# A change to a kernel

A Trainium2 kernel in raw Bass. Each change is traced through the code before it is run; then its result is given, and at the end why.

## The inputs

From the reference program:

~~~python
kernel_name = 'mk_gps_d2_gnn_r8_309ef2'
~~~

The reference program's inputs, by name, type and shape:

~~~text
x: float32 [1250, 1024]
src: int32 [20000]
dst: int32 [20000]
edge_type_2: int32 [20000]
L0_gnn_W: float32 [1024, 1024]
L0_gnn_b: float32 [1024]
L0_mix_W_qkv: float32 [1024, 3072]
L0_mix_gamma: float32 [1024]
L0_mix_beta: float32 [1024]
L0_mix_W_out: float32 [1024, 1024]
L0_mix_b_out: float32 [1024]
L0_ffn_w_gate: int32 [384, 1024]
L0_ffn_w_up: int32 [384, 1024]
L0_ffn_w_down: int32 [1024, 384]
L1_gnn_ln_weight: float32 [1024]
L1_gnn_W_rel: float32 [2, 1024, 286]
L1_gnn_W_root: float32 [1024, 286]
L1_gnn_conv_bias: float32 [286]
L1_gnn_wo_weight: float32 [286, 1024]
L1_mix_w_qkv: float32 [3072, 1024]
L1_mix_w_out: float32 [1024, 1024]
L1_mix_b_out: float32 [1024]
L1_ffn_Wg: float32 [1024, 8]
L1_ffn_W1: float32 [8, 1024, 256]
L1_ffn_b1: float32 [8, 256]
L1_ffn_W2: float32 [8, 256, 1024]
L1_ffn_b2: float32 [8, 1024]
~~~

## The kernel

This version passes the check below. Parts that the changes do not touch are left out, as marked.

~~~python
from contextlib import ExitStack
import numpy as np
import concourse.bass as bass
from concourse import mybir
F32 = mybir.dt.float32
F16 = mybir.dt.float16
I16 = mybir.dt.int16
I32 = mybir.dt.int32
U32 = mybir.dt.uint32
ALU = mybir.AluOpType
ACT = mybir.ActivationFunctionType
AX = mybir.AxisListType
NODES, DIM, EDGES = 1250, 1024, 20000
TN, NT = 125, 10
# ... lines 15 to 22 left out
NE, HE = 8, 256
# ... lines 24 to 28 left out
XS, WS, QS, VS, OS0 = 2.0**10, 2.0**8, 2.0**3, 2.0**6, 2.0**6
PS = QS * QS * DH**0.5
OS1, GS, AS, HS, YS = 2.0**4, 2.0**6, 2.0**6, 2.0**4, 2.0**4
SLOTS = [("mix0_qkv", PAIRS), ("mix0_out", 4), ("gnn0", 4), ("ffn_up", 3), ("ffn_down", 1),
         ("gnn1", 3), ("gnn1_out", 1), ("mix1_qkv", PAIRS), ("mix1_out", 4), ("moe", 2 * NE)]
ATT = 16 + 6 * NT
TILES = [("mix0", PAIRS * ATT), ("mix0_out", 4 * NT), ("gnn0", 4 * NT), ("agg0", 2 * NT), ("ffn_up", 18),
         ("ffn_down", 2 * NT), ("gnn1", 5 * NT), ("gnn1_out", 2 * NT), ("mix1", PAIRS * 18),
         ("mix1_out", 4 * NT), ("gate", 30), ("moe", 26 * NE - 6)]
TURNS = [("ln0", NT), ("lnO", NT), ("agg0", 2 * NT), ("ln1", NT), ("ln2", NT), ("gnn1", NT), ("tO", NT), ("ln3", NT)]
# ... lines 39 to 41 left out
        out[name] = at
        at += n
    return out
SLOT0, TILE0, TURN0 = firsts(SLOTS), firsts(TILES), firsts(TURNS)
Z0 = firsts([(n, NT) for n in ("ln0", "lnO", "agg0", "ln1", "ln2", "tO", "ln3")])
H0 = firsts([(n, NT) for n in ("ln0", "lnO", "ln1", "ln2", "gnn1", "tO", "ln3")])
# ... lines 48 to 55 stand in the diff
        return v if self.reg is None else self.reg * self.per + v
    def link(self, ins):
# ... lines 58 to 66 stand in the diff
        assert self.local == self.per, (self.local, self.per)
        self.base, self.local, self.reg = self.base + n * self.per, 0, None
def build_program(nc, A, out, upto="moe"):
    last = STAGES.index(upto)
    def on(stage):
        return STAGES.index(stage) <= last
    with ExitStack() as ctx:
        def region(name, size):
            t = ctx.enter_context(nc.sbuf_tensor(name, [128, size // 2], F16))
            def view(off, dt, *shape, parts=128):
                n = int(np.prod(shape)) * (4 if dt in (F32, I32, U32) else 2)
# ... lines 78 to 87 left out
        def sb(name, shape, dt):
            return ctx.enter_context(nc.sbuf_tensor(name, shape, dt))
        def sem(name):
            return ctx.enter_context(nc.semaphore(name))
# ... lines 92 to 156 left out
        b1t = R2(24000, F32, 2, NE)
        b2r = R2(24064, F32, DIM, parts=NE)
        scT = R2(28160, F32, NODES, parts=NE)
        wg_f = R2(33160, F32, KD, NE)
        wg_h, wg_l = R2(33416, F16, KD, NE), R2(33544, F16, KD, NE)
        gs = [R2(33672 + 320 * j, F32, NT, NE, parts=TN) for j in range(8)]
        g1 = [R2(36232 + 40 * j, F32, NT, parts=TN) for j in range(4)]
        gid = R2(36392, F32, NE, parts=TN)
        ident = sb("ident", [128, 128], F32)
        fold = sb("fold", [128, DH], F32)
        stats = sb("stats", [TN, 2, 2, 6], F32)
        mv = sb("mv", [TN, 2, 2], F32)
# ... lines 169 to 174 stand in the diff
        deg = sb("deg", [TN, 3, NT], F32)
        st_ids = sb("st_ids", [1, NST], F32)
        st_off = sb("st_off", [1, NST], F32)
        st_offi = sb("st_offi", [1, NST], I32)
        lnw = sb("lnw", [128, KD], F32)
        dens = sb("dens", [TN, 4], F32)
        kvs = sb("kvs", [128, 2, 130], F32)
# ... lines 182 to 187 left out
        const_ready = sem("const_ready")
# ... lines 189 to 197 left out
        st_ready = sem("st_ready")
# ... lines 199 to 204 left out
        dve_chain, act_chain, pool_chain = sem("dve_chain"), sem("act_chain"), sem("pool_chain")
# ... lines 206 to 232 left out
        b_free = sem("b_free")
        iota_ready, l_loaded, rn_ready, y_min = sem("iota_ready"), sem("l_loaded"), sem("rn_ready"), sem("y_min")
        y_exp = sem("y_exp")
        y_done = sem("y_done")
        e_min, e_exp, e_relu, k_done = sem("e_min"), sem("e_exp"), sem("e_relu"), sem("k_done")
# ... lines 238 to 243 stand in the diff
        DMAS = [0]
        for name, count in SLOTS:
            for _ in range(count):
                DMAS.append(DMAS[-1] + 1)
        def slot_dmas(n0, j, per=2):
            return (DMAS[n0 + 1] + (j * per if j is not None else 0)) * 16
        def load(eng, n, dst, src):
            if not isinstance(n, int) or n > 0:
                eng.wait_ge(w_split, n)
            eng.dma_start(dst, src).then_inc(w_loaded, 16)
        def one(ap):
            return ap.rearrange("a p n -> p (a n)")
        def turn_view(s, blocks=KD, parts=128, width=TN):
            if blocks <= 4:
                return pt[0:parts, s, 0, 0:blocks * width].rearrange("p (k n) -> p k n", n=width)
            return pt[0:parts, s, :, 0:4 * width].rearrange("p b (k n) -> p b k n", n=width)
        def nodes_of(t, i):
            return t[:, :, bass.ds(i * TN, TN)].rearrange("p (b k) n -> p b k n", b=2)
        def row(t, i):
            return t[:, bass.ds(i, 1)].rearrange("p a n -> p (a n)")
        def piped(make, copy, eng, chain=None, per=0):
            make(0, 0)
            with eng.Fori(0, NT // 2 - 1) as j:
                if chain:
                    chain.enter(j, per)
                for s in range(2):
                    make(j * 2 + (s + 1), 1 - s)
                    copy(j * 2 + s, s)
            if chain:
                chain.leave(NT // 2 - 1)
            make(NT - 1, 1)
            copy(NT - 2, 0)
            copy(NT - 1, 1)
# ... lines 277 to 298 stand in the diff
                if stage in NORM0:
                    act.wait_ge(st_ready, i + (NORM0[stage] + 1))
                act.wait_ge(turn_done, i + (r0 - 1))
                if stage == "ln2" and not (isinstance(i, int) and i < 2):
                    act.wait_ge(zx_added, i - 1)
                q = nc.scalar.activation(z[s][:, 0:DIM], row(src, i), ACT.Identity, bias=nbias[:, s],
                                         scale=rstd[:, s]) if stage in NORM0 else \
                    nc.scalar.activation(z[s][:, 0:DIM], row(src, i), ACT.Copy)
                q.then_inc(signal or z_ready, 1)
                if stage == "ln2":
                    act.wait_ge(z_ready, i + (Z0[stage] + 1))
                    nc.scalar.activation(bcast[0], z[s][:, 0:DIM], ACT.Square,
                                         accum_out=ssq[:, bass.ds(i, 1)]).then_inc(sq_done, 1)
            def copy(i, s):
                act.wait_ge(turn_done, i + (r0 + 1))
                nc.scalar.activation(nodes_of(hi, i), turn_view(s), ACT.Copy, scale=scale).then_inc(turn_hi, 1)
            piped(make, copy, act)
        def turn_pe(pe, stage):
            r0 = TURN0[stage]
            with pe.Fori(0, NT // 2) as j:
                for s in range(2):
                    pe.wait_ge(z_ready, j * 2 + (Z0[stage] + s + 1))
# ... lines 321 to 327 left out
        def wait_ring(pe, T):
            if not isinstance(T, int) or T >= 4:
                pe.wait_ge(evac, T - 3)
        def three(o, terms):
            n, first = len(terms), None
            for k, (ah, al, bh, bl) in enumerate(terms):
# ... lines 334 to 338 left out
        def gemm_nodes(pe, n, T, b, s, xh, xl, nk, width, chunks, kparts=None, begin=True):
            pe.wait_ge(w_split, n + 1)
            kp = kparts or [128] * nk
            Wh, Wl = (w[s][:, 0:nk * width * chunks].rearrange("p (k n) -> p k n", k=nk) for w in (wh, wl))
            for i in range(NT):
                for c in range(chunks):
                    t = i * chunks + c
                    wait_ring(pe, T + t)
                    cols, at = slice(c * width, (c + 1) * width), slice(i * TN, (i + 1) * TN)
                    x, m = three(ps[0:TN, (b + t) % 4, 0:width],
# ... lines 349 to 353 left out
        def gemm_features(pe, T, b, Wh, Wl, begin=False):
            for c, (off, w) in enumerate(CH):
# ... lines 356 to 361 left out
        def out_loop(eng, stage, tile_stage, body):
            n0, T0 = SLOT0[stage], TILE0[tile_stage]
            with eng.Fori(0, 2) as j:
                for s in range(2):
                    body(j * 2 + (n0 + s), j * (2 * NT) + (T0 + s * NT), (T0 + s * NT) % 4, s, j * 2 + s)
        def add_to_x(dve, T, b, i, cols, scale):
            dve.wait_ge(mm_done, T + 1)
            x = X[:, i, cols]
            nc.vector.scalar_tensor_tensor(x, ps[0:TN, b % 4, 0:x.shape[1]], scale, x,
                                           ALU.mult, ALU.add).then_inc(evac, 1)
        def whole_nodes(T, b, width, chunks, body):
# ... lines 373 to 395 left out
        def qkv0_act(act, p, T, s):
            for j in range(2):
                for c, (off, w) in enumerate(CH):
                    t = 3 * j + c
                    act.wait_ge(mm_done, T + (t + 1))
                    if t == 0 and not (isinstance(p, int) and p == 0):
                        act.wait_ge(shuffled, p * SHUF)
                    nc.scalar.activation(scr[2 * j][:, off:off + w], ps[:, t % 4, 0:w], ACT.Copy,
                                         scale=QS / (XS * WS)).then_inc(hi_done, 1)
            for i in range(NT):
                t = 6 + i
                act.wait_ge(mm_done, T + (t + 1))
                if i == 0 and not (isinstance(p, int) and p < 2):
                    act.wait_ge(p_used, p * 60 - 60)
                nc.scalar.activation(Vst[s][:, i, :, 0:DH],
                                     ps[0:TN, t % 4, 0:128].rearrange("p (h d) -> p h d", h=2), ACT.Copy,
                                     scale=VS / (XS * WS)).then_inc(hi_done, 1)
        def qkv0_dve(dve, p, T, s):
# ... lines 414 to 421 left out
            for i in range(NT):
                t = 6 + i
                dve.wait_ge(hi_done, T + (t + 1))
                nc.vector.scalar_tensor_tensor(
                    Vst[s][:, i, :, DH:128], ps[0:TN, t % 4, 0:128].rearrange("p (h d) -> p h d", h=2),
                    VS / (XS * WS), Vst[s][:, i, :, 0:DH], ALU.mult, ALU.subtract).then_inc(evac, 1)
        SHUF = 12 * 16
        def shuffle(eng, p, T, s):
            eng.wait_ge(evac, T + 6)
            if not (isinstance(p, int) and p < 2):
                eng.wait_ge(p_used, p * 60 - 60)
            for h in range(2):
                rows = slice(h * DH, (h + 1) * DH)
                for half in range(2):
                    to = slice(half * DH, (half + 1) * DH)
                    eng.dma_start(Kst[s][h][to], scr[2 + half][rows]).then_inc(shuffled, 16)
                    for j in range(2):
                        eng.dma_start(Qst[s][h][j][to], scr[j][rows]).then_inc(shuffled, 16)
        GROUPS = [(h, c) for h in range(2) for c in range(3)]
        SKEW = 2
        def attn_pe(pe, p, T, s):
            units = [(g, kb) for g in range(6) for kb in range(NT)]
# ... lines 444 to 496 left out
        def acc_act(act, p, g):
# ... lines 498 to 502 left out
            nc.scalar.activation(ot[h][:, off:off + w], pt[:, 0, g % 2, 0:w], ACT.Copy,
                                 scale=1.0 / (PS * VS)).then_inc(acc_out, 1)
        def fold_act(act, p, h):
            act.wait_ge(fold_done, p * 2 + (h + 1))
            nc.scalar.activation(
                O0[:, :, bass.ds(p * 128 + h * DH, DH)].rearrange("p (a b) d -> p a b d", a=2),
                pt[0:TN, 1, :, 0:5 * DH].rearrange("p a (b d) -> p a b d", d=DH), ACT.Copy).then_inc(fold_out, 1)
# ... lines 510 to 531 left out
        def pairs1(eng, first, second, chain=None, per=0):
# ... lines 533 to 584 left out
        def _(pe):
            pe.wait_ge(const_ready, 1)
# ... lines 587 to 598 left out
            if on("lnO"):
                pe.wait_ge(fold_out, HEADS)
                turn_pe(pe, "lnO")
                pe.wait_ge(turn_lo, TURN0["lnO"] + NT)
# ... lines 603 to 662 left out
            if on("ln2"):
                turn_pe(pe, "ln2")
                pe.wait_ge(turn_lo, TURN0["ln2"] + NT)
# ... lines 666 to 729 left out
            if on("moe"):
# ... lines 731 to 733 left out
                for i in range(NT):
                    at = slice(i * TN, (i + 1) * TN)
                    _, m = three(ps[0:TN, T % 4, i * NE:(i + 1) * NE],
# ... lines 737 to 740 left out
                for a in range(3):
                    t = TILE0["gate"] + 7 + a
                    wait_ring(pe, t)
                    for l in range(4 if a < 2 else 2):
                        m = nc.tensor.matmul(ps[0:NE, t % 4, l * TN:(l + 1) * TN], gs[5][:, 4 * a + l],
# ... lines 746 to 756 left out
        def _(act):
            for i in range(-1, NT):
                if i + 1 < NT:
                    s = (i + 1) % 2
                    act.wait_ge(st_ready, i + 2)
                    if i + 1 >= 2:
                        act.wait_ge(turn_done, i)
                    nc.scalar.activation(z[s][:, 0:DIM], xin[s], ACT.Identity, bias=nbias[:, s],
                                         scale=rstd[:, s]).then_inc(z_ready, 1)
                if i >= 0:
                    act.wait_ge(turn_done, i + 1)
                    nc.scalar.activation(nodes_of(XTh, i), turn_view(i % 2), ACT.Copy, scale=XS).then_inc(turn_hi, 1)
            if on("mix0"):
                mix0(act, qkv0_act, attn_act)
            if on("lnO"):
                norm_act(act, "lnO", OT0h, OS0, signal=z_normed)
            if on("agg0"):
                T0, r0 = TILE0["agg0"], TURN0["agg0"]
                with act.Fori(0, NT // 2) as j:
                    for s in range(2):
# ... lines 777 to 779 left out
                        nc.scalar.activation(ATh[s], t32, ACT.Copy).then_inc(at_hi, 1)
# ... lines 781 to 783 left out
            if on("ffn"):
                for u in range(9):
# ... lines 786 to 790 left out
                    nc.scalar.activation(sg[u % 2][:, 0:w], ps[:, T % 4, 0:w], ACT.Silu,
                                         scale=1.0 / (127.0 * XS)).then_inc(sg_ready, 1)
            if on("ln2"):
                norm_act(act, "ln2", XTh, XS)
            if on("gnn1"):
                T0 = TILE0["gnn1"] + NT
                for r in range(NREL):
                    for i in range(NT):
# ... lines 799 to 803 left out
                        nc.scalar.activation(Hh[r][:, i, 0:FF], ps[0:TN, T % 4, 0:FF], ACT.Copy,
                                             scale=rn[:, 1, i:i + 1]).then_inc(h_hi, 1)
                with act.Fori(0, NT // 2) as q:
                    for r in range(NREL):
                        act.wait_ge(c_loaded[r], q * 16 + 16)
                        act.wait_ge(mm_done, q * 4 + (TILE0["gnn1"] + 3 * NT + 2 * r - 2))
                        nc.scalar.activation(Bh[r], Bi[r], ACT.Copy).then_inc(c_hi, 1)
# ... lines 811 to 813 left out
                for i in range(NT):
                    act.wait_ge(turn_done, r0 + i + 1)
                    nc.scalar.activation(yTh[0:FB, :, i * TN:(i + 1) * TN], turn_view(i % 2, 3, FB), ACT.Copy,
                                         scale=YS).then_inc(turn_hi, 1)
            if on("mix1"):
                def soft(T, b, E, s, view):
                    e = s
                    act.wait_ge(mm_done, T + 1)
                    if not isinstance(E, int) or E >= 2:
                        act.wait_ge(k_done, E - 1)
                    nc.scalar.activation(view(er[e]), view(ps[:, b % 4, :]), ACT.Relu,
                                         scale=1.0 / (XS * WS)).then_inc(e_relu, 1)
                    act.wait_ge(evac, T + 1)
                    nc.scalar.activation(view(er[2 + e]), view(er[2 + e]), ACT.Exp).then_inc(e_exp, 1)
                pairs1(act, lambda p, T, b, s: soft_tiles(soft, p, T, b, s), lambda p, T, b, s: None)
            if on("mix1_out"):
                act.wait_ge(evac, TILE0["mix1_out"])
                norm_act(act, "tO", XTh, OS1, src=O1)
            if on("ln3"):
                norm_act(act, "ln3", XTh, XS)
# ... lines 834 to 856 stand in the diff
            ch.link(g.affine_select(out=ident[:, :], in_=ident[:, :], compare_op=ALU.not_equal, fill=1.0,
                                    base=0, pattern=[[-1, 128]], channel_multiplier=1))
            for b in (0, -DH):
                ch.link(g.affine_select(out=fold[:, :], in_=fold[:, :], compare_op=ALU.not_equal, fill=1.0,
                                        base=b, pattern=[[-1, DH]], channel_multiplier=1))
            ch.link(g.affine_select(out=lower, in_=lower, compare_op=ALU.is_gt, fill=0.0,
                                    base=0, pattern=[[1, 128]], channel_multiplier=-1))
            g.iota(key_ids, pattern=[[1, NB]], base=0, channel_multiplier=0, allow_small_or_imprecise_dtypes=True)
            ch.link(g.iota(st_ids[:, :], pattern=[[1, NST]], base=0, channel_multiplier=0,
# ... lines 866 to 871 stand in the diff
            def split(n, s, width, parts=128, scale=WS, dmas=None):
                if not isinstance(n, int) or n >= 2:
                    pool.wait_ge(slot_begun, n)
                if scale == 1.0:
                    pool.wait_ge(w_float, n - SLOT0["ffn_up"] + 1)
                else:
                    pool.wait_ge(w_loaded, DMAS[n + 1] * 16 if isinstance(n, int) else dmas)
                if width == KD * FF:
# ... lines 880 to 889 stand in the diff
                    ch.enter(j, 4)
                    for s in range(2):
                        split(j * 2 + (n0 + s), (n0 + s) % 2, width, dmas=j * 32 + DMAS[n0 + s + 1] * 16)
# ... lines 893 to 899 stand in the diff
            def add_bias(n, bias):
                pool.wait_ge(b_loaded, 16 * n)
                for i in range(NT):
                    if n == 3:
                        pool.wait_ge(xr_loaded[i], 16)
                    g.tensor_tensor(X[:, i], X[:, i], bias, ALU.add).then_inc(x_biased, 1)
            for i in range(NT):
                norm_scale(pool, ch, "ln0", i, i % 2)
# ... lines 908 to 911 left out
            for t in range(ET):
                g.indirect_dma_start(edges_d, bass.IndirectOffsetOnAxis(pos[:, t:t + 1], 0),
                                     rec[:, t, :], None).then_inc(e_moved, 16)
            if on("mix0"):
                split_loop(2, 6, 3072)
            if on("lnO"):
                split(8, 0, 2048)
                pool.wait_ge(b_loaded, 32)
                def affine(i, s):
                    v = z[s][:, 0:DIM]
# ... lines 922 to 928 stand in the diff
                    split(n, n % 2, 2048)
            if on("gnn0"):
                split_loop(12, 4, 2048)
            if on("build"):
                g.iota(iota_n, pattern=[[1, NODES]], base=0, channel_multiplier=0,
                       allow_small_or_imprecise_dtypes=True).then_inc(iota_ready, 1)
            if on("build"):
                pool.wait_ge(deg_ready, 1)
                ch.link(g.tensor_scalar(deg[:, 0], deg[:, 0], 1.0, None, ALU.add))
                g.tensor_tensor(deg[:, 0], deg[:, 0], halves[:, :], ALU.pow).then_inc(dis_ready, 1)
# ... lines 939 to 945 left out
            if on("ffn"):
                for n in range(16, 20):
                    split(n, n % 2, 2048 if n < 19 else 3072, scale=1.0)
            if on("ln2"):
                pool.wait_ge(l_loaded, 32)
                split(20, 0, KD * FF)
                def residual(i, s):
# ... lines 953 to 959 stand in the diff
                split(21, 1, KD * FF)
                split(22, 0, KD * FF)
                split(23, 1, 3072, FB)
            if on("mix1"):
                split_loop(24, 8, 3072)
# ... lines 965 to 971 left out
            if on("moe"):
                split_loop(36, 16, 2048)
        @block.sync
        def _(sp):
            for j, n in enumerate(("src", "dst", "edge_type_2")):
                sp.dma_start(ei[:, j], A[n].rearrange("(p t) -> p t", p=EP)).then_inc(e_loaded, 16)
            sp.dma_start(lnw[:, :], A["ln_weight"]).then_inc(l_loaded, 16)
            x_t = A["x"].rearrange("(t p) c -> t p c", p=TN)
            for i in range(NT):
# ... lines 981 to 983 left out
                if i == 1:
                    load(sp, 0, wst, A["w_mix0"][0])
            if last >= 0:
                load(sp, 1, wst, A["w_mix0"][1])
            if on("mix0"):
                load(sp, 2, wst, A["w_mix0"][2])
                shuffle(sp, 0, 0, 0)
                load(sp, 3, wst, A["w_mix0"][3])
                shuffle(sp, 1, 16, 1)
                with sp.Fori(1, 3) as j:
                    for s in range(2):
                        p = j * 2 + s
                        load(sp, p + 2, wst, one(A["w_mix0"][bass.ds(p + 2, 1)]))
                        shuffle(sp, p, p * ATT + (16 - ATT), s)
                if on("lnO"):
                    load(sp, 8, wst[:, 0:2048], A["w_out0"][0])
                shuffle(sp, 6, 16 + 5 * ATT, 0)
                shuffle(sp, 7, 16 + 6 * ATT, 1)
            if on("lnO"):
                sp.wait_ge(shuffled, SHUF * PAIRS)
                for j, n in enumerate(("L0_mix_gamma", "L0_mix_beta")):
                    sp.dma_start(bcast[j], A[n].unsqueeze(0).to_broadcast([TN, DIM])).then_inc(b_loaded, 16)
            if on("mix0_out"):
                for i in range(NT):
                    sp.wait_ge(turn_done, TURN0["lnO"] + i + 1)
                    sp.dma_start(X[:, i], x_t[i]).then_inc(xr_loaded[i], 16)
                sp.wait_ge(z_ready, Z0["lnO"] + NT)
                for j, n in enumerate(("L0_mix_b_out", "L0_gnn_b")):
                    sp.dma_start(bcast[j], A[n].unsqueeze(0).to_broadcast([TN, DIM])).then_inc(b_loaded, 16)
                    sp.wait_ge(b_loaded, 16 * (3 + j))
                for n in (9, 10, 11):
                    load(sp, n, wst[:, 0:2048], A["w_out0"][n - 8])
            if on("gnn0"):
                with sp.Fori(0, 4) as i:
                    load(sp, i + 12, wst[:, 0:2048], one(A["w_gnn0"][bass.ds(i, 1)]))
# ... lines 1019 to 1022 left out
            if on("ffn"):
                load(sp, 16, wsti[:, 0:2048], A["w_up0"][0])
# ... lines 1025 to 1027 left out
            if on("ffn"):
                for n in (17, 18):
                    load(sp, n, wsti[:, 0:2048], A["w_up0"][n - 16])
                load(sp, 19, wsti, A["w_down0"][0])
            if on("ln2"):
                load(sp, 20, wst[:, 0:KD * FF], A["w_gnn1"][0])
                sp.wait_ge(mm_done, TILE0["gnn1"])
                sp.dma_start(cbias, A["L1_gnn_conv_bias"].unsqueeze(0).to_broadcast([TN, FF])).then_inc(l_loaded, 16)
            if on("gnn1"):
                for n in (21, 22):
                    load(sp, n, wst[:, 0:KD * FF], A["w_gnn1"][n - 20])
                sp.wait_ge(w_split, 23)
                sp.dma_start(wst[0:FB, :], A["w_gnn1_out"]).then_inc(w_loaded, 16)
# ... lines 1041 to 1043 left out
                with sp.Fori(1, 5) as q:
                    for r in range(NREL):
                        sp.wait_ge(c_lo, q * 2 + (r - 1))
                        sp.dma_start(Bi[r], bv[r, bass.ds(q, 1)].rearrange("q p b c -> p (q b) c")
                                     ).then_inc(c_loaded[r], 16)
            if on("mix1"):
                with sp.Fori(0, PAIRS) as i:
                    load(sp, i + 24, wst, one(A["w_mix1"][bass.ds(i, 1)]))
            if on("mix1_out"):
                load(sp, 32, wst[:, 0:2048], A["w_out1"][0])
                sp.wait_ge(evac, TILE0["mix1_out"])
                sp.dma_start(bcast[1], A["L1_mix_b_out"].unsqueeze(0).to_broadcast([TN, DIM])).then_inc(b_loaded, 16)
                for n in (33, 34, 35):
                    load(sp, n, wst[:, 0:2048], A["w_out1"][n - 32])
            if on("moe"):
                sp.wait_ge(turn_done, TURN0["tO"] + NT)
                sp.dma_start(b1t, A["b1"]).then_inc(gate_w, 16)
                sp.dma_start(b2r, A["L1_ffn_b2"]).then_inc(gate_w, 16)
                sp.dma_start(wg_f, A["L1_ffn_Wg"].rearrange("(k p) e -> p k e", p=128)).then_inc(gate_w, 16)
                sp.dma_start(gid, A["rev"].unsqueeze(0).to_broadcast([TN, NE])).then_inc(gate_w, 16)
                with sp.Fori(0, 2 * NE) as i:
                    load(sp, i + 36, wst[:, 0:2048], one(A["w_moe"][bass.ds(i, 1)]))
            out_t = out.rearrange("(t p) c -> t p c", p=TN)
            for i in range(NT if on("mix0") else 0):
                if upto == "moe":
                    sp.wait_ge(evac, MT1 + 26 * (NE - 1) + 2 * i + 2)
                else:
                    sp.wait_ge(finished, 1)
                sp.dma_start(out_t[i], X[:, i]).then_inc(stored, 16)
            if on("mix0"):
                sp.wait_ge(stored, 16 * NT)
            else:
                sp.wait_ge(finished, 1)
                sp.wait_ge(e_moved, 16 * ET)
# ... lines 1078 to 1086 stand in the diff
                    dve.wait_ge(x_loaded[s], 16 * ((i + 1) // 2 + 1))
                    norm_stats(ch, i + 1, s, xin[s])
                if i >= 0:
                    turn_lows(dve, "ln0", i, i % 2, XTh, XTl, XS)
            dve.wait_ge(e_loaded, 48)
            dve.wait_ge(const_ready, 1)
# ... lines 1093 to 1096 left out
            for b in range(2, NT):
                ch.link(stt(blkf, srcf, float(TN * b), blkf, ALU.is_ge, ALU.add))
            ch.link(stt(keyf, blkf, float(NREL), keyf, ALU.mult, ALU.add))
            ch.link(stt(rec[:, :, 0], blkf, -float(TN), srcf, ALU.mult, ALU.add))
            ch.link(v.memset(zero, 0.0))
            ch.link(v.tensor_tensor(mask, keyf.unsqueeze(1).to_broadcast([EP, NB, ET]),
                                    key_ids.unsqueeze(2).to_broadcast([EP, NB, ET]), ALU.is_equal))
            ch.link(v.tensor_tensor_scan(cum, mask.rearrange("p b t -> p (b t)"), zero, 0.0, ALU.add, ALU.add))
# ... lines 1105 to 1111 left out
            ch.link(v.tensor_scalar(smalli, pt[0:EP, 0, 1, 0:NB], float(ST - 1), None, ALU.add))
            ch.link(v.tensor_scalar(smalli, smalli, ST.bit_length() - 1, None, ALU.logical_shift_right))
            ch.link(v.tensor_copy(small[:, 2], smalli))
            ch.link(v.tensor_tensor_scan(small[:, 3], small[:, 2], zero[:, 0:NB], 0.0, ALU.add, ALU.add))
            ch.link(v.tensor_tensor(small[:, 4], small[:, 3], small[:, 2], ALU.subtract))
            ch.link(stt(small[:, 5], small[:, 4], float(ST), pt[0:EP, 0, 0, 0:NB], ALU.mult, ALU.add))
            ch.link(v.tensor_tensor(small[:, 6], small[:, 5], small[:, 1], ALU.subtract))
            ch.link(v.tensor_tensor(small[:, 7], small[:, 6], small[:, 0], ALU.add))
            ch.link(v.tensor_scalar(small[:, 8], small[:, 7], -1.0, None, ALU.add))
            ch.link(v.tensor_tensor(cum3, cum3, small[:, 8].unsqueeze(2).to_broadcast([EP, NB, ET]), ALU.add))
            ch.link(v.tensor_tensor(cum3, cum3, mask, ALU.mult))
            ch.link(v.tensor_reduce(posf, cum3.rearrange("p b t -> p t b"), AX.X, ALU.add))
            v.tensor_copy(pos, posf).then_inc(e_pos, 1)
            dve.wait_ge(e_pos, 1)
            ch.link(v.tensor_tensor(st_cmp, st_ids[:, :].unsqueeze(2).to_broadcast([1, NST, NB]),
                                    small[0:1, 3].unsqueeze(1).to_broadcast([1, NST, NB]), ALU.is_ge))
            ch.link(v.tensor_reduce(st_off[:, :], st_cmp, AX.X, ALU.add))
# ... lines 1129 to 1132 left out
            if on("lnO"):
                dve.wait_ge(fold_out, HEADS)
                norm_dve(dve, ch, "lnO", OT0h, OT0l, OS0, src=O0)
            if on("mix0_out"):
                dve.wait_ge(x_biased, NT)
                out_loop(dve, "mix0_out", "mix0_out", lambda n, T, b, s, i: whole_nodes(
                    T, b, 256, 1, lambda T, b, k, c: add_to_x(dve, T, b, k, bass.ds(i * 256, 256),
                                                              1.0 / (OS0 * WS))))
            if on("gnn0"):
                dve.wait_ge(b_loaded, 64)
                tmp = [z[s][:, 0:256] for s in range(2)]
                def put_g(T, b, i, cols, u):
                    dve.wait_ge(mm_done, T + 1)
                    stt(tmp[u], ps[0:TN, b % 4, 0:256], 1.0 / (XS * WS), bcast[1][:, cols],
                        ALU.mult, ALU.add).then_inc(evac, 1)
# ... lines 1148 to 1151 left out
                with dve.Fori(0, 2) as j:
                    ch.enter(j, 2 * NT)
                    for s in range(2):
                        for i in range(NT):
                            put_g(j * (2 * NT) + (T0 + s * NT + i), T0 + s * NT + i, i,
                                  bass.ds(j * 512 + s * 256, 256), i % 2)
                ch.leave(2)
            if on("build"):
# ... lines 1160 to 1165 left out
                def hot(st, q, first=False):
                    if not first:
                        dve.wait_ge(oh_used, st * 4 + (q - 3))
                    e = es[:, bass.ds(st, 1), q].rearrange("p a c -> p (a c)")
                    v.tensor_scalar(ohd[q], iota_n, e[:, 1:2], None, ALU.is_equal)
                    v.tensor_scalar(ohs[q], iota_n[:, 0:126], e[:, 0:1], None, ALU.is_equal).then_inc(oh_ready, 1)
                def add_rows(st, s):
                    off = dve.value_load(st_offi[0:1, bass.ds(st, 1)], min_val=0, max_val=(NB - 1) * NODES)
                    dve.wait_ge(oh_used, st * 4 + 4)
                    dve.wait_ge(b_free, st + 2)
                    rows = flat[:, bass.ds(off, NODES)]
                    v.tensor_tensor(rows, rows, pb[s][0:TN, 0:NODES], ALU.add).then_inc(b_free, 1)
# ... lines 1178 to 1189 left out
                ch.link(v.tensor_reduce(deg[:, 0], Bc.rearrange("p (i r) n -> p i (r n)", r=NREL), AX.X, ALU.add))
# ... lines 1191 to 1194 left out
            if on("agg0"):
                T0, r0 = TILE0["agg0"], TURN0["agg0"]
                def make(i, s):
                    dve.wait_ge(turn_done, i * 2 + (r0 - 2))
                    v.tensor_tensor(z[s], row(Bc, i * 2), row(Bc, i * 2 + 1), ALU.add).then_inc(z_ready, 1)
# ... lines 1200 to 1202 left out
                    v.tensor_tensor(t32[:, 0:KD].rearrange("p (b k) n -> p b k n", b=2), turn_view(0, parts=TN),
                                    deg[:, 1, 0:KD].rearrange("p (b k) -> p b k", b=2).unsqueeze(3)
                                    .to_broadcast([TN, 2, 4, TN]), ALU.mult).then_inc(turn_lo, 1)
# ... lines 1206 to 1211 left out
                    stt(d, ident[0:TN, 0:TN], deg[:, 1, bass.ds(i, 1)], d, ALU.mult, ALU.add).then_inc(t_ready, 1)
                def put(i, s):
                    for c in range(2):
                        T, x = i * 2 + (T0 + c), row(X, i)[:, c * 512:(c + 1) * 512]
                        dve.wait_ge(mm_done, T + 1)
                        stt(x, ps[0:TN, (T0 + 2 * s + c) % 4, :], deg[:, 2, bass.ds(i, 1)], x,
                            ALU.mult, ALU.add).then_inc(evac, 1)
# ... lines 1219 to 1223 left out
            if on("ffn"):
                def to_float(n, width):
                    dve.wait_ge(w_loaded, 16 * DMAS[n + 1])
                    v.tensor_copy(wst[:, 0:width], wsti[:, 0:width]).then_inc(w_float, 1)
# ... lines 1228 to 1249 left out
            if on("gnn1"):
                dve.wait_ge(sq_done, NT)
                dve.wait_ge(l_loaded, 48 - 16)
                v.tensor_scalar(ssq[:, :], ssq[:, :], 1.0 / DIM, 1e-6, ALU.mult, ALU.add).then_inc(ms_ready, 1)
                dve.wait_ge(ms_root, 1)
                ch.link(v.tensor_scalar(rn[:, 0], ssq[:, :], 1.0 / (XS * WS), None, ALU.mult))
                v.tensor_scalar(rn[:, 1], ssq[:, :], HS / (XS * WS), None, ALU.mult).then_inc(rn_ready, 1)
# ... lines 1257 to 1262 left out
                for i in range(NT):
                    T = T0 + i
                    dve.wait_ge(mm_done, T + 1)
                    stt(y[:, i, 0:FF], ps[0:TN, T % 4, 0:FF], rn[:, 0, i:i + 1], cbias, ALU.mult,
                        ALU.add).then_inc(evac, 1)
# ... lines 1268 to 1278 left out
                def mean_add(q, r, c0):
                    for l in range(2):
# ... lines 1281 to 1288 left out
                        stt(yy, o[:, 0:FF], dens[:, 1:2], yy, ALU.mult, ALU.add).then_inc(evac, 1)
# ... lines 1290 to 1304 left out
                stt(y, ye, -1.0, y, ALU.add, ALU.add).then_inc(y_done, 1)
# ... lines 1306 to 1314 left out
            if on("mix1"):
# ... lines 1316 to 1318 left out
                def first1(p, T, b, s):
                    for t in range(13):
# ... lines 1321 to 1335 left out
                        v.tensor_tensor(o, vw(er[e]), vw(er[2 + e]), ALU.add).then_inc(k_done, 1)
                def second1(p, T, b, s):
# ... lines 1338 to 1344 left out
                    for a in range(5):
# ... lines 1346 to 1351 left out
                        v.tensor_tensor(O1[:, 2 * a:2 * a + 2, bass.ds(p * 128, 128)]
                                        .rearrange("p l (h d) -> p l h d", h=2),
                                        o[:, :, 0:128].rearrange("p l (h d) -> p l h d", h=2),
                                        dd.unsqueeze(3).to_broadcast([TN, 2, 2, DH]), ALU.mult).then_inc(evac, 1)
                pairs1(dve, first1, second1, ch, 20)
            if on("mix1_out"):
                piped(lambda i, s: None, lambda i, s: turn_lows(dve, "tO", i, s, XTh, XTl, OS1), dve)
                dve.wait_ge(x_biased, 2 * NT)
                out_loop(dve, "mix1_out", "mix1_out", lambda n, T, b, s, i: whole_nodes(
                    T, b, 256, 1, lambda T, b, k, c: add_to_x(dve, T, b, k, bass.ds(i * 256, 256),
                                                              1.0 / (OS1 * WS))))
# ... lines 1363 to 1365 left out
            if on("moe"):
                dve.wait_ge(gate_w, 64)
                ch.link(v.tensor_scalar(wg_h, wg_f, WS, None, ALU.mult))
                stt(wg_l, wg_f, WS, wg_h, ALU.mult, ALU.subtract).then_inc(gate_split, 1)
                T = TILE0["gate"]
                def wide(a):
                    return a.unsqueeze(2).to_broadcast([TN, NT, NE])
                revs = gid.unsqueeze(1).to_broadcast([TN, NT, NE])
                dve.wait_ge(mm_done, T + 1)
                v.tensor_scalar(gs[0], ps[0:TN, T % 4, 0:NT * NE].rearrange("p (i e) -> p i e", e=NE),
                                1.0 / (XS * WS), None, ALU.mult).then_inc(evac, 1)
# ... lines 1377 to 1380 left out
                ch.link(v.tensor_reduce(g1[1], gs[2], AX.X, ALU.add))
# ... lines 1382 to 1390 left out
                ch.link(stt(gs[1], gs[6], -2.0, gs[3], ALU.mult, ALU.add))
                pick(gs[1], gs[7])
                ch.link(v.tensor_tensor(gs[6], gs[6], gs[7], ALU.add))
                ch.link(v.tensor_tensor(gs[3], gs[3], gs[6], ALU.mult))
                ch.link(v.tensor_reduce(g1[1], gs[3], AX.X, ALU.add))
                ch.link(v.reciprocal(g1[1], g1[1]))
                ch.link(v.tensor_tensor(gs[5], gs[3], wide(g1[1]), ALU.mult))
                v.tensor_scalar(gs[6], gs[5], 1.0 / WS, None, ALU.mult).then_inc(scores_ready, 1)
                dve.wait_ge(scores_ready, 1)
                def up(eng, e, T, s, b=None):
                    b = T if b is None else b
                    for h in range(2):
                        for c, (off, w) in enumerate(CH):
# ... lines 1404 to 1406 left out
                            v.tensor_scalar(m, ps[:, (b + t) % 4, 0:w], 1.0 / (XS * WS), b1t[:, h, bass.ds(e, 1)],
                                            ALU.mult, ALU.add).then_inc(evac, 1)
# ... lines 1409 to 1411 left out
                def down(eng, e, T, s, b):
                    for i in range(NT):
                        for c in range(2):
# ... lines 1415 to 1418 left out
                            stt(x, ps[0:TN, (b + t) % 4, :], gs[6][:, i, bass.ds(e, 1)], x,
                                ALU.mult, ALU.add).then_inc(evac, 1)
                up(dve, 0, MT0, 0)
                for a in range(3):
                    t, w = TILE0["gate"] + 7 + a, (500, 500, 250)[a]
                    dve.wait_ge(mm_done, t + 1)
                    v.tensor_copy(scT[:, 500 * a:500 * a + w], ps[0:NE, t % 4, 0:w]).then_inc(evac, 1)
# ... lines 1426 to 1428 left out
            if upto != "moe":
                ends = {"mix0": (fold_out, HEADS), "mix0_out": (evac, TILE0["gnn0"]), "gnn0": (evac, TILE0["agg0"]),
                        "agg0": (evac, TILE0["ffn_up"]), "ffn": (evac, TILE0["gnn1"]), "ln2": (zx_added, NT),
                        "gnn1": (evac, TILE0["mix1"]), "mix1": (evac, TILE0["mix1_out"]),
                        "mix1_out": (evac, TILE0["gate"])}
                if upto in ends:
                    dve.wait_ge(*ends[upto])
# ... lines 1436 to 1439 left out
def lay_out(inputs):
    a = {n: np.ascontiguousarray(inputs[n]) for n in _INS}
    def kp(w):
        w = np.asarray(w)
        return w.reshape(w.shape[0] // 128, 128, -1).transpose(1, 0, 2)
    def chunks(w, n):
        w = kp(w)
        return np.ascontiguousarray(np.stack([w[:, :, i:i + n].reshape(128, -1) for i in range(0, w.shape[2], n)]))
    def pairs(w):
        w = kp(w).reshape(128, KD, 3, PAIRS, 128)
        return np.ascontiguousarray(w.transpose(3, 0, 1, 2, 4).reshape(PAIRS, 128, -1))
    a["w_mix0"] = pairs(inputs["L0_mix_W_qkv"])
    a["w_out0"] = chunks(inputs["L0_mix_W_out"], 256)
    a["w_gnn0"] = chunks(np.asarray(inputs["L0_gnn_W"]).T, 256)
    gate, up = (kp(np.asarray(inputs[n]).T).reshape(128, KD, 3, 128) for n in ("L0_ffn_w_gate", "L0_ffn_w_up"))
    a["w_up0"] = np.ascontiguousarray(np.stack([gate, up], 3).transpose(2, 0, 1, 3, 4).reshape(3, 128, -1))
    a["w_down0"] = np.ascontiguousarray(kp(np.asarray(inputs["L0_ffn_w_down"]).T).reshape(1, 128, -1))
    rel = np.asarray(inputs["L1_gnn_W_rel"])
    a["w_gnn1"] = np.ascontiguousarray(np.stack([kp(w).reshape(128, -1) for w in
                                                 (inputs["L1_gnn_W_root"], rel[0], rel[1])]))
    wo = np.asarray(inputs["L1_gnn_wo_weight"])
    a["w_gnn1_out"] = np.ascontiguousarray(np.pad(wo, ((0, FFP - FF), (0, 0))).reshape(3, FB, DIM)
                                           .transpose(1, 0, 2).reshape(FB, 3 * DIM))
    a["w_mix1"] = pairs(np.asarray(inputs["L1_mix_w_qkv"]).T)
    a["w_out1"] = chunks(np.asarray(inputs["L1_mix_w_out"]).T, 256)
    w1 = [kp(w).reshape(128, -1) for w in np.asarray(inputs["L1_ffn_W1"])]
    w2 = [kp(w).reshape(128, -1) for w in np.asarray(inputs["L1_ffn_W2"])]
    order = [w1[0]]
    for e in range(NE - 1):
        order += [w1[e + 1], w2[e]]
# ... lines 1470 to 1488 stand in the diff
~~~

## The check

Each version is built for the chip and then run in the instruction-level simulator with its race detector on. The run must end, and the outputs must be finite and agree with the reference within bounds. A version can fail by a data race, a semaphore race, a deadlock, NaN or inf, wrong values, a read of memory that it has not written, or a refusal by the build. The simulator fills memory that was never written with NaN and refuses most reads of bytes that still belong to an earlier tile. The race detector takes semaphore waits and drains, with what follows from them, as order. Queue order serves between TensorE's matmuls and transposes, except in the row-tile case below; on another engine it does not order a compute instruction's write after an earlier compute instruction's read, whatever the distance. It also counts as data races, when nothing orders them, two engines on one PSUM bank and 32-partition quadrant, reads included; two matmuls from different row tiles of one tiling mode into one bank and quadrant; and two Pool instructions in which different Q7 cores both read or both write the same 16 partitions, the cores being counted from each operand's start partition. A wait on an engine's compute instruction covers its earlier compute instructions. Most reads of SBUF or PSUM bytes last written under another tensor's name are refused, padding included.

## Change 1, to the kernel above

~~~diff
--- before.py
+++ after.py
@@ -48,8 +48,7 @@
 STAGES = ["ln0", "sort", "mix0", "lnO", "mix0_out", "gnn0", "build", "agg0", "ln1", "ffn", "ln2", "gnn1",
           "mix1", "mix1_out", "ln3", "moe"]
 class Chain:
-    def __init__(self, eng, sem, const):
-        self.const = const
+    def __init__(self, eng, sem):
         self.eng, self.sem, self.base, self.local, self.reg, self.per = eng, sem, 0, 0, None, 0
     def value(self):
         v = self.base + self.local
@@ -58,9 +57,9 @@
         ins.then_inc(self.sem, 1)
         self.local += 1
         self.eng.wait_ge(self.sem, self.value())
-    def link_const(self, ins):
-        self.link(ins)
-        self.eng.wait_ge(self.const, 1)
+    def add(self, ins):
+        ins.then_inc(self.sem, 1)
+        self.local += 1
     def enter(self, reg, per):
         self.base, self.local, self.reg, self.per = self.base + self.local, 0, reg, per
     def leave(self, n):
@@ -169,6 +168,10 @@
         rstd = sb("rstd", [TN, 2, 1], F32)
         veps = sb("veps", [TN, 2, 1], F32)
         halves = sb("halves", [TN, NT], F32)
+        negm = sb("negm", [TN, 2, 1], F32)
+        units = sb("units", [128, 4], F32)
+        tick = sb("tick", [TN, 2], F32)
+        b1s = sb("b1s", [128, 2, 2], F32)
         nbias = sb("nbias", [TN, 2, 1], F32)
         ssq = sb("ssq", [TN, NT], F32)
         rn = sb("rn", [TN, 2, NT], F32)
@@ -238,6 +241,7 @@
         kv_done, kv_out, o_done = sem("kv_done"), sem("kv_out"), sem("o_done")
         gate_w, gate_split, g_exp, g_mask, scores_ready = (sem("gate_w"), sem("gate_split"), sem("g_exp"),
                                                            sem("g_mask"), sem("scores_ready"))
+        b1_ready = sem("b1_ready")
         m_hi, m_done = sem("m_hi"), sem("m_done")
         finished, stored = sem("finished"), sem("stored")
         block = ctx.enter_context(nc.Block())
@@ -277,22 +281,22 @@
         NORM0 = {"ln0": 0, "lnO": NT, "ln1": 2 * NT, "ln2": 3 * NT, "ln3": 4 * NT}
         def norm_stats(ch, i, s, tile):
             nc.vector.bn_stats(stats[:, s, 0], tile[:, 0:512])
-            ch.link_const(nc.vector.bn_stats(stats[:, s, 1], tile[:, 512:1024]))
+            ch.link(nc.vector.bn_stats(stats[:, s, 1], tile[:, 512:1024]))
+            ch.add(nc.vector.tensor_copy(tick[:, 1:2], tick[:, 0:1]))
             nc.vector.bn_aggr(mv[:, s], stats[:, s].rearrange("p a b -> p (a b)")).then_inc(mv_ready, 1)
         def norm_scale(pool, ch, stage, i, s):
             pool.wait_ge(mv_ready, i + (NORM0[stage] + 1))
-            pool.wait_ge(const_ready, 1)
-            ch.link(nc.gpsimd.tensor_scalar(veps[:, s], mv[:, s, 1:2], 1e-5, None, ALU.add))
-            ch.link_const(nc.gpsimd.tensor_tensor(rstd[:, s], veps[:, s], halves[:, 0:1], ALU.pow))
-            nc.gpsimd.tensor_scalar(nbias[:, s], mv[:, s, 0:1], rstd[:, s], -1.0,
-                                    ALU.mult, ALU.mult).then_inc(st_ready, 1)
+            ch.add(nc.gpsimd.tensor_tensor(negm[:, s], mv[:, s, 0:1], units[0:TN, 0:1], ALU.mult))
+            ch.link(nc.gpsimd.tensor_tensor(veps[:, s], mv[:, s, 1:2], units[0:TN, 1:2], ALU.add))
+            ch.link(nc.gpsimd.tensor_tensor(rstd[:, s], veps[:, s], halves[:, 0:1], ALU.pow))
+            nc.gpsimd.tensor_tensor(nbias[:, s], negm[:, s], rstd[:, s], ALU.mult).then_inc(st_ready, 1)
         def turn_lows(dve, stage, i, s, hi, lo, scale):
             dve.wait_ge(turn_hi, i + (H0[stage] + 1))
             nc.vector.scalar_tensor_tensor(nodes_of(lo, i), turn_view(s), scale, nodes_of(hi, i),
                                            ALU.mult, ALU.subtract).then_inc(turn_lo, 1)
         def norm_dve(dve, ch, stage, hi, lo, scale, src=X):
             piped(lambda i, s: norm_stats(ch, i, s, row(src, i)),
-                  lambda i, s: turn_lows(dve, stage, i, s, hi, lo, scale), dve, ch, 2)
+                  lambda i, s: turn_lows(dve, stage, i, s, hi, lo, scale), dve, ch, 4)
         def norm_act(act, stage, hi, scale, src=X, signal=None):
             r0 = TURN0[stage]
             def make(i, s):
@@ -834,23 +838,26 @@
             if on("moe"):
                 def up(eng, e, T, s, b=None):
                     b = T if b is None else b
+                    nc.scalar.activation(b1s[:, s], (b1t[:, :, bass.ds(e, 1)] if not isinstance(e, int)
+                                                     else b1t[:, :, e:e + 1]).rearrange("p h a -> p (h a)"),
+                                         ACT.Copy).then_inc(b1_ready, 1)
+                    act.wait_ge(b1_ready, e + 1)
                     for h in range(2):
                         for c, (off, w) in enumerate(CH):
                             t = 3 * h + c
                             act.wait_ge(mm_done, T + (t + 1))
-                            act.wait_ge(gate_w, 64)
                             nc.scalar.activation(MHh[s][:, h, off:off + w], ps[:, (b + t) % 4, 0:w], ACT.Relu,
-                                                 bias=b1t[:, h, bass.ds(e, 1)] if not isinstance(e, int)
-                                                 else b1t[:, h, e:e + 1],
+                                                 bias=b1s[:, s, h:h + 1],
                                                  scale=1.0 / (XS * WS)).then_inc(m_hi, 1)
                 act.wait_ge(g_mask, 1)
                 nc.scalar.activation(gs[2], gs[1], ACT.Exp).then_inc(g_exp, 1)
+                act.wait_ge(gate_w, 64)
                 up(act, 0, MT0, 0)
                 experts(act, up, lambda *a: None)
         @block.gpsimd
         def _(pool):
             g = nc.gpsimd
-            ch = Chain(pool, pool_chain, const_ready)
+            ch = Chain(pool, pool_chain)
             for t, v in ((ident[:, :], 0.0), (fold[:, :], 0.0), (lower, 1.0), (minus, -1.0)):
                 ch.link(g.memset(t, v))
             g.memset(ones, 1.0)
@@ -866,6 +873,8 @@
                            allow_small_or_imprecise_dtypes=True))
             ch.link(g.memset(kvs[:, :, :], 0.0))
             ch.link(g.memset(halves[:, :], -0.5))
+            for c, u in enumerate((-1.0, 1e-5, WS, 1.0)):
+                ch.link(g.memset(units[:, c:c + 1], u))
             g.memset(st_off[:, :], 0.0).then_inc(const_ready, 1)
             pool.wait_ge(const_ready, 1)
             pool.dma_start(edges_d.rearrange("(p s) c -> p (s c)", p=128), minus).then_inc(e_clear, 16)
@@ -880,10 +889,9 @@
                     v = wst[:, 0:width].rearrange("p (k n) -> p k n", k=KD)
                     ch.link(g.tensor_tensor(v, v, lnw[:, :].unsqueeze(2).to_broadcast([128, KD, FF]), ALU.mult))
                 w, hi = wst[0:parts, 0:width], wh[s][0:parts, 0:width]
-                pool.wait_ge(const_ready, 1)
                 if scale != 1.0:
-                    ch.link_const(g.tensor_scalar(w, w, scale, None, ALU.mult))
-                ch.link(g.tensor_copy(hi, w))
+                    ch.link(g.tensor_tensor(w, w, units[0:parts, 2:3].to_broadcast([parts, width]), ALU.mult))
+                ch.link(g.tensor_tensor(hi, w, units[0:parts, 3:4].to_broadcast([parts, width]), ALU.mult))
                 g.tensor_tensor(wl[s][0:parts, 0:width], w, hi, ALU.subtract).then_inc(w_split, 1)
             def split_loop(n0, count, width):
                 with pool.Fori(0, count // 2) as j:
@@ -893,7 +901,7 @@
                 ch.leave(count // 2)
             def norm_pool(stage):
                 with pool.Fori(0, NT // 2) as j:
-                    ch.enter(j, 4)
+                    ch.enter(j, 6)
                     for s in range(2):
                         norm_scale(pool, ch, stage, j * 2 + s, s)
                 ch.leave(NT // 2)
@@ -922,7 +930,7 @@
                     pool.wait_ge(z_normed, i + 1)
                     ch.link(g.tensor_tensor(v, v, bcast[0], ALU.mult))
                     g.tensor_tensor(v, v, bcast[1], ALU.add).then_inc(z_ready, 1)
-                piped(lambda i, s: norm_scale(pool, ch, "lnO", i, s), affine, pool, ch, 6)
+                piped(lambda i, s: norm_scale(pool, ch, "lnO", i, s), affine, pool, ch, 8)
             if on("mix0_out"):
                 add_bias(3, bcast[0])
                 for n in (9, 10, 11):
@@ -953,7 +961,7 @@
                     pool.wait_ge(z_ready, i + (Z0["ln2"] + 1))
                     x = row(X, i)
                     g.tensor_tensor(x, x, z[s][:, 0:DIM], ALU.add).then_inc(zx_added, 1)
-                piped(lambda i, s: norm_scale(pool, ch, "ln2", i, s), residual, pool, ch, 4)
+                piped(lambda i, s: norm_scale(pool, ch, "ln2", i, s), residual, pool, ch, 6)
             if on("gnn1"):
                 pool.wait_ge(ms_ready, 1)
                 g.tensor_tensor(ssq[:, :], ssq[:, :], halves[:, :], ALU.pow).then_inc(ms_root, 1)
@@ -1078,9 +1086,10 @@
         @block.vector
         def _(dve):
             v = nc.vector
-            ch = Chain(dve, dve_chain, const_ready)
+            ch = Chain(dve, dve_chain)
             def stt(o, a, scalar, b, op0, op1):
                 return v.scalar_tensor_tensor(o, a, scalar, b, op0, op1)
+            ch.link(v.memset(tick[:, :], 0.0))
             for i in range(-1, NT):
                 if i + 1 < NT:
                     s = (i + 1) % 2
@@ -1470,19 +1479,16 @@
     a["w_moe"] = np.ascontiguousarray(np.stack(order + [w2[NE - 1]]))
     a["b1"] = np.ascontiguousarray(np.asarray(inputs["L1_ffn_b1"]).reshape(NE, 2, 128).transpose(2, 1, 0))
     a["ln_weight"] = np.ascontiguousarray(np.asarray(inputs["L1_gnn_ln_weight"]).reshape(KD, 128).T)
-    a["rev"] = np.arange(NE, 0, -1).astype(np.float32)
+    a["rev"] = np.arange(NE, 0, -1, dtype=np.float32)
     return a
-def make_program(arrays, upto="moe"):
+def kernel(**inputs):
     import concourse.bacc as bacc
+    from concourse.bass_utils import run_bass_kernel_spmd
+    arrays = lay_out(inputs)
     nc = bacc.Bacc("TRN2", target_bir_lowering=False, num_devices=1)
     A = {n: nc.dram_tensor(f"in_{n}", v.shape, mybir.dt.from_np(v.dtype), kind="ExternalInput").ap()
          for n, v in arrays.items()}
     out = nc.dram_tensor("out_0", (NODES, DIM), F32, kind="ExternalOutput").ap()
-    build_program(nc, A, out, upto)
-    return nc
-def kernel(**inputs):
-    from concourse.bass_utils import run_bass_kernel_spmd
-    arrays = lay_out(inputs)
-    nc = make_program(arrays)
+    build_program(nc, A, out)
     r = run_bass_kernel_spmd(nc, [{f"in_{n}": v for n, v in arrays.items()}], core_ids=[0])
     return r.results[0]["out_0"]
~~~

### Trace

1. The hunks, in order.
- `Chain`: `const` and `link_const` go; `add` increments and counts without waiting.
- Allocation: `negm` [125,2,1], `units` [128,4], `tick` [125,2], `b1s` [128,2,2], all F32.
- Semaphore `b1_ready`.
- `norm_stats`: a `tick` copy goes in before `bn_aggr`. `norm_scale`: rewritten with `tensor_tensor` on `negm` and `units`. `norm_dve` per 2 to 4.
- ACT `up`: bias copied into `b1s[:, s]`; one `gate_w` wait ahead of the first `up`.
- Pool: `Chain` arguments; four `units` memsets; `split` uses `units` columns 2 and 3; per counts 4→6, 6→8, 4→6.
- DVE: `Chain` arguments, a `tick` memset.
- Host: `rev` dtype form; `make_program` folded into `kernel`.

2. Chain counts. Does each loop's constant match its increments?
- DVE `norm_stats` gives one `link` and one `add`, so 2 per call; `piped` calls `make` twice a trip, 4 in all, which is the new per.
- Before the loop `make(0, 0)` leaves local 2, and `enter` folds that into base B. Trip 0 waits B+1 and B+3, trip 2 waits B+9 and B+11, trip 3 (last of 4) B+13 and B+15. `leave(4)` adds 16 and finds local 4.
- Pool `norm_scale` gives add, link, link: 3. `norm_pool` has two calls, 6. lnO adds one printed link from `affine`, (3+1)·2 = 8. ln2 has no link in `residual`, 6.
- `split` still makes two links when `scale != 1.0`, so `split_loop` keeps 4.
The `assert` in `leave` holds for all of these.

3. Can a wait be met by a different increment because `add` does not wait? On Pool, from value v, `negm` raises to v+1 and `veps` to v+2, and the link waits v+2, so both must be complete. On DVE the `tick` increment is followed by the next call's bn_stats link, which waits for the sum of both. All increments of a chain come from one engine and every wait asks for the full count so far. No smaller subset reaches it.

4. The removed const waits. Who needed them?
- Pool: `pool.wait_ge(const_ready, 1)` stands right after the last setup memset, before any `norm_scale` or `split`, so the repeated waits added nothing. `halves` and every `units` column are linked as well.
- DVE: `link_const` held the first `norm_stats` behind constants. Now the ln0 loop runs without that. It reads `xin` (guarded by `x_loaded`), `stats`, `tick`, `pt` and `XTh` (guarded by `turn_hi`); the `tick` memset is linked on DVE itself. After the loop comes `dve.wait_ge(const_ready, 1)`, before the constants are used in the sort.
- PE: `pe.wait_ge(const_ready, 1)` opens its block.
Nothing printed loses its only order.

5. `norm_stats` hazards. `bn_stats` into `stats[:, s, 0]` and `[.., 1]`: the link covers both before `bn_aggr`, since a wait on an engine's compute instruction covers its earlier compute instructions. The Trainium skill warns that a same-engine read after write on VectorE is not safe without a semaphore; this link is that semaphore.
- Write of `stats[:, s]` at i after the `bn_aggr` read at i-2: the link at i-1 was issued after that `bn_aggr` and waits past it.
- `tick[:, 1:2]` is written again in each call; the call's link precedes the copy and covers the copy of the previous call. `tick[:, 0:1]` is written once, by the linked memset.

6. `norm_scale` hazards. `negm` is written from `mv[:, s, 0:1]` after `mv_ready` reaches i+1. `nbias` reads `negm` and `rstd` after two links, the first of which includes the `negm` increment, so both are written.
- Overwriting `negm[:, 0]` at i=2 after `nbias` read it at i=0: the links of i=1 follow `nbias` 0 in the queue and cover it. `veps` is covered by the `rstd` link of its own call.
- Overwriting `mv[:, 0]` by `bn_aggr` 2: in ln0, DVE first runs `turn_lows(0)`? The order printed is stats 1, turn_lows 0, stats 2; `turn_lows(0)` waits `turn_hi` 1, which follows `z_ready` and hence `st_ready` 1, and that covers the `negm` and `veps` reads. The same chain protects `rstd` and `nbias` from the ACT read at i=0.
- Q7 cores: every operand starts at partition 0, so core k works on the same 16 partitions each time.
The value is (-mean)·rstd, the same product as before, and eps is the same fp32 constant.

7. `split`. `units[0:parts, 2:3].to_broadcast([parts, width])` supplies 256 and column 3 supplies 1.0. For n=23, parts is `FB`, and both inputs start at 0. `w` in place is linked before `hi` reads it, and `hi` is linked before `wl`. Multiplying by 1.0 into F16 rounds as the copy did. GpSimd may take two SBUF operands; no PSUM is involved. Closed on values and order.

8. `up` on ACT. Is `b1t` there before the copy? `act.wait_ge(gate_w, 64)` precedes `up(act, 0, MT0, 0)`, and 64 is all four DMAs on `gate_w`, none of them behind ACT's `up`. Later experts follow in program order.
- Read after write: copy e increments `b1_ready`, and ACT waits e+1 before using `b1s[:, s, h:h+1]`, a [128,1] F32 bias. For e=0 it waits 1, for e=1 it waits 2, for e=7 it waits 8. That needs each e once and in order; `experts` is left out, though `w_moe` is ordered that way and `up` already indexes by e.
- Write after read: copy e=2 writes `b1s[:, 0]` that expert 0's activations read. Between them stands the wait of expert 1, `b1_ready` ≥ 2, on a copy issued after expert 0's activations; it covers them. The same holds for 7 against 5.

9. Shape of the copy: is `b1t[:, :, e:e+1]`, [128,2,1] with h step 8, mergeable by `"p h a -> p (h a)"`? The trailing dim has size 1, so one step of 8 and count 2 describes it: [128,2], matching `b1s[:, s]`. How the builder treats a size-1 trailing dim there is not shown; arithmetically the merged pattern exists. The dynamic offset as an ACT input is the form `row(src, i)` takes.

10. Host and space. `build_program(nc, A, out)` takes `upto="moe"` by default; `rev` keeps 8..1 in float32. The new tensors hold 8, 16, 8 and 16 bytes per partition, small growth. Whether left-out lines call `link_const` cannot be seen.

11. Weighing. No certain fault emerged. The riskiest new access is the rewriting of `b1s[:, s]`, closed by `act.wait_ge(b1_ready, e + 1)` in the intervening expert; next is the size-1 merge in the build. The forecast is a pass.

Verdict before the run: it passes the check (chance of passing: 84 in 100).

### Result

The version passed the check.

## Why change 1 passed

A near version failed with a data race:

~~~text
RaceCondition: Single-core race (core 0)
READ(tick) without proper synchronization with prior op WRITE(tick) which is Pool instruction #23, but this READ is only synchronized with Pool instructions through #4.
Prior Instruction I-15562 :  PL Memset wait:S[pool_chain]>=15 out=[dt.float32@tick_set:[[1, 125], [1, 1]]] mode=Const constant=0  update:S[pool_chain]++1
Current Instruction I-17024 : DVE TensorCopy wait:S[dve_chain]>=1 out=[dt.float32@tick_set:[[1, 125], [1, 1]]] in=[dt.float32@tick_set:[[1, 125], [1, 1]]] 
~~~

From that version to this one (the hunks that bear on the fault; 2 others are left out):

~~~diff
--- before.py
+++ after.py
@@ -171,5 +171,5 @@
         negm = sb("negm", [TN, 2, 1], F32)
         units = sb("units", [128, 4], F32)
-        tick = sb("tick", [TN, 1], F32)
+        tick = sb("tick", [TN, 2], F32)
         b1s = sb("b1s", [128, 2, 2], F32)
         nbias = sb("nbias", [TN, 2, 1], F32)
@@ -283,5 +283,5 @@
             nc.vector.bn_stats(stats[:, s, 0], tile[:, 0:512])
             ch.link(nc.vector.bn_stats(stats[:, s, 1], tile[:, 512:1024]))
-            nc.vector.tensor_copy(tick[:, :], tick[:, :])
+            ch.add(nc.vector.tensor_copy(tick[:, 1:2], tick[:, 0:1]))
             nc.vector.bn_aggr(mv[:, s], stats[:, s].rearrange("p a b -> p (a b)")).then_inc(mv_ready, 1)
         def norm_scale(pool, ch, stage, i, s):
@@ -876,5 +876,4 @@
             for c, u in enumerate((-1.0, 1e-5, WS, 1.0)):
                 ch.link(g.memset(units[:, c:c + 1], u))
-            ch.link(g.memset(tick[:, :], 0.0))
             g.memset(st_off[:, :], 0.0).then_inc(const_ready, 1)
             pool.wait_ge(const_ready, 1)
@@ -1091,4 +1090,5 @@
             def stt(o, a, scalar, b, op0, op1):
                 return v.scalar_tensor_tensor(o, a, scalar, b, op0, op1)
+            ch.link(v.memset(tick[:, :], 0.0))
             for i in range(-1, NT):
                 if i + 1 < NT:
~~~

The easiest place to break is `tick`, a tile that exists only to be copied between `bn_stats` and `bn_aggr`. In the passing version DVE itself clears it: `ch.link(v.memset(tick[:, :], 0.0))` stands before the ln0 loop, and the link waits for the memset before the first copy reads `tick[:, 0:1]`. The copy writes the other column, `tick[:, 1:2]`, and `ch.add` puts it on `dve_chain`, so the next call's link covers it before that column is written again.

The near version cleared `tick` on Pool with `ch.link(g.memset(tick[:, :], 0.0))`. That link orders only Pool. The first `norm_stats` calls run before DVE's `dve.wait_ge(const_ready, 1)`, and this change also drops `link_const`, which made DVE wait for the constants. The message names that pair: the Pool memset, "#23", against a DVE TensorCopy that is synchronized with Pool only "through #4".

The rule comes from the check and the message: a write on one engine and a read on another need a semaphore path. The near version's copy also read and wrote one column with no increment of its own. The message does not report that pair, so whether it would have raced is not run.

On a chip. No chip run of this version is shown, and a pass in the simulator leaves that open.

The trace in hindsight. The forecast was right. Step 5 decided it, with "`tick[:, 0:1]` is written once, by the linked memset" and the link that covers the previous copy; step 4 adds that "the `tick` memset is linked on DVE itself". Recounted: DVE waits at B+1, B+3, then B+9, B+11 in trip 2 and B+13, B+15 in trip 3, and `leave(4)` adds 16; Pool's 6, 8 and 6 and the `b1_ready` waits 1, 2 and 8 hold. One detail of step 2 is wrong without effect: at lnO `make(0, 0)` does not leave local at 2 but adds 2 to what the `tick` memset, the ln0 calls and the sort links left there, and `enter` folds the whole sum into B. Step 8 rests on the left-out `experts`, step 9 on the builder's handling of a size-1 dimension, step 10 on unseen `link_const` callers; the pass settles these three for the build and the simulator. The trace ranked `b1s`, not `tick`, as riskiest.

To carry over. When a change removes an engine's wait for constants, check for each helper tile it adds which engine initializes it and whether the first reader on another engine has a semaphore path to that write.
